# A change to a kernel

A Trainium2 kernel in raw Bass. Each change is traced through the code before it is run; then its result is given, and at the end why.

## The inputs

The reference program's inputs, by name, type and shape:

~~~text
L0_attn_hidden_states: float32 [4, 2048, 256]
L0_attn_Wq: float32 [256, 256]
L0_attn_bq: float32 [256]
L0_attn_Wk: float32 [256, 256]
L0_attn_bk: float32 [256]
L0_attn_Wv: float32 [256, 256]
L0_attn_bv: float32 [256]
L0_attn_Wproj: float32 [16, 256]
L0_attn_log_bandwidth: float32 [16]
L0_ffn_gate_w: float32 [256, 64]
L0_ffn_shared_gate_w: float32 [256, 1]
L0_ffn_shared_gate_up_w: float32 [256, 1024]
L0_ffn_shared_down_w: float32 [512, 256]
L0_ffn_expert_gate_up_w: float32 [64, 256, 256]
L0_ffn_expert_down_w: float32 [64, 128, 256]
~~~

## The kernel

This version passes the check below. Parts that the changes do not touch are left out, as marked.

~~~python
import concourse.bass as bass
from concourse import mybir
from contextlib import ExitStack
fp32 = mybir.dt.float32
u32 = mybir.dt.uint32
i32 = mybir.dt.int32
ALU = mybir.AluOpType
ACT = mybir.ActivationFunctionType
AX = mybir.AxisListType
NB, NT, C, H, D = 4, 2048, 256, 16, 16
KB = NT // 128
NE, CAP, TOPK = 64, 128, 8
NI, NS = 128, 512
TOK = NB * NT
NTILE = TOK // 128
NZB = 5
NTB = 8
VW = KB * C + 16
SLOTS = 256
def view(a, offset, dims):
    return bass.AP(a.tensor, a.offset + offset, [list(a.ap[0])] + [list(d) for d in dims])
def rows_at(blk):
    return 6 + 10 * blk
def route_at(blk):
    return 52 + 6 * blk
def shared_at(blk):
    return 76 + 22 * blk
def front_at(b, blk):
    return 8 + 26 * blk if b == 0 else 176 + 16 * blk
def timetable(b):
    pe, dv, ac, sy = [], [], [], []
    if b:
        p = b - 1
        for k in range(4):
            r = rows_at(k)
            sy += [(r - 3, "a", p, k), (r + 5, "x1", p, k), (r + 8, "h", p, k)]
            dv += [(r, "cst", p, k), (r + 2, "cn", p, k), (r + 4, "xst", p, k), (r + 6, "hn", p, k),
                   (r + 10, "hT", p, k), (r + 14, "lg", p, k)]
            ac += [(r + 10, "hT", p, k)]
            pe += [(r + 7, "hT", p, k, 0), (r + 7, "hT", p, k, 1), (r + 11, "lg", p, k)]
            r = route_at(k)
            dv += [(r, "rm", p, k), (r + 1, "re", p, k), (r + 5, "sc", p, k), (r + 5, "sm", p, k)]
            ac += [(r + 2, "ex", p, k)]
            pe += [(r + 2, "mT", p, k)]
            sy += [(r + 7, "cum", p, k), (r + 8, "w2", p, k)]
            r = shared_at(k)
            pe += [(r, "sT", p, k, 0), (r, "sT", p, k, 1)]
            dv += [(r + 3, "sT", p, k)]
            ac += [(r + 3, "sT", p, k)]
            for m in range(4):
                for up in range(2):
                    s = r + 4 + 2 * (2 * m + up)
                    pe += [(s, "gu", p, k, m, up)]
                    if up:
                        dv += [(s + 4, "gu", p, k, m)]
                    else:
                        ac += [(s + 3, "gu", p, k, m)]
            for i in range(2):
                s = r + 23 + 2 * i
                pe += [(s, "dn", p, k, i)]
                dv += [(s + 4, "dn", p, k, i)]
            sy += [(r + 30, "y", p, k)]
            sy += [((72, shared_at(0) + 5, shared_at(1) + 9, shared_at(2) + 9)[k], "hf", p, k)]
    if b + 1 < NB:
        f = b + 1
        for k in range(4):
            r = front_at(b, k)
            sy += [(r - 3 if k == 0 else front_at(b, k - 1) + 7, "x", f, k)]
            dv += [(r, "fst", f, k), (r + 2, "fn", f, k), (r + 6, "xT", f, k, 0), (r + 6, "xT", f, k, 1)]
            pe += [(r + 3, "xT", f, k, 0), (r + 3, "xT", f, k, 1)]
            for i in range(2):
                pe += [(r + 7 + i, "v", f, k, i)]
                dv += [(r + 10 + i, "v", f, k, i)]
            for j, s in enumerate((9, 11, 13, 14)):
                pe += [(r + s, "p", f, k, j)]
                dv += [(r + s + 3, "p", f, k, j)]
            pe += [(r + 17, "mx", f, k)]
            dv += [(r + 21, "mx", f, k)]
        r = front_at(b, 3)
        sy += [(r + 22, "zq", f)]
        pe += [(r + 22, "zT", f)]
        dv += [(r + 25, "nz", f)]
    zq_slot = front_at(b, 3) + 22
    for n in range(NZB, NB * H):
        if (n - NZB) // H == b:
            s = 64 * ((n - NZB) % H // 4) + 61 + (n - NZB) % 4
            sy += [(s if n // H == b else max(s, zq_slot + 1), "zb", n)]
    if b == 0:
        sy += [(12 + 14 * i, "zero", i) for i in range(NTILE // 4)]
    key = lambda e: e[0]
    return sorted(pe, key=key), sorted(dv, key=key), sorted(ac, key=key), sorted(sy, key=key)
def bank_uses():
    use, fills = {}, [0] * 8
    def take(unit, k):
        use[unit] = (k, fills[k])
        fills[k] += 1
    ring = 0
    for unit in front0_order():
        take(unit, ring % 7)
        ring += 1
    for q in range(16):
        for nn in range(4):
            take(("q", q, nn), nn)
        for t in range(4):
            take(("qt", q, t), 7)
    ring = 0
    for b in range(NB):
        for e in timetable(b)[0]:
            take(e[1:], 4 + ring % 3)
            ring += 1
    for unit in tail_order():
        take(unit, 4 + ring % 3)
        ring += 1
    take(("pv",), 7)
    for g in range(8):
        for i in range(2):
            take(("pk", g, i), 7)
    for n in range(NE):
        take(("et", n), n % 2)
        take(("eg", n), 2)
        take(("ed", n), 3)
    return use, fills
def front0_order():
    o = []
    for s in range(7):
        if s < 4:
            o += [("xT", 0, s, 0), ("xT", 0, s, 1)]
        if 1 <= s < 5:
            o += [("p", 0, s - 1, j) for j in range(4)]
        if 2 <= s < 6:
            o += [("mx", 0, s - 2)]
    o += [("zT", 0)]
    return o + [("v", 0, k, i) for k in range(4) for i in range(2)]
def gate_units(b, k):
    return [("gu", b, k, m, up) for m in range(4) for up in range(2)]
def tail_first():
    b = NB - 1
    o = [("hT", b, 0, 0), ("hT", b, 0, 1), ("hT", b, 1, 0), ("hT", b, 1, 1), ("lg", b, 0)]
    o += [("hT", b, 2, 0), ("hT", b, 2, 1), ("lg", b, 1), ("hT", b, 3, 0), ("hT", b, 3, 1), ("lg", b, 2), ("lg", b, 3)]
    g = gate_units(b, 0)
    o += g[0:4] + [("mT", b, 0)] + g[4:6] + [("mT", b, 1)] + g[6:8] + [("mT", b, 2)]
    return o + [("mT", b, 3), ("dn", b, 0, 0), ("dn", b, 0, 1)]
def tail_shared():
    b = NB - 1
    o = []
    for k in range(1, 4):
        o += gate_units(b, k) + [("dn", b, k, 0), ("dn", b, k, 1)]
    return o
def shared_in_step(n):
    o = tail_shared()
    return o[2 * (n + 1):2 * (n + 1) + 2]
def slots_in_step(n):
    if n % 8 == 3 and n // 8 + 2 < 8:
        return n // 8 + 2
    return None
def tail_order():
    o = tail_first() + [("fs", 0, 0), ("fs", 0, 1), ("fs", 1, 0), ("fs", 1, 1)]
    for n in range(-1, NE + 1):
        g = slots_in_step(n)
        if g is not None:
            o += [("fs", g, 0), ("fs", g, 1)]
        o += shared_in_step(n)
    return o
class Pace:
    def __init__(self, entries):
        self.entries, self.at = entries, 0
    def due(self, slot):
        o = []
        while self.at < len(self.entries) and self.entries[self.at][0] <= slot:
            o.append(self.entries[self.at][1:])
            self.at += 1
        return o
class Count:
    def __init__(self):
        self.n = 0
    def up(self, k=1):
        self.n += k
        return self.n
def build(nc, x, WqT, bq, WkT, bk, WvT, bv, WpT, lbw, gates_w, sgu_w, sdn_w, egu_w, edn_w, out):
    with ExitStack() as ctx:
        pe, act, dve, pool, sp = nc.tensor, nc.scalar, nc.vector, nc.gpsimd, nc.sync
        def sb(name, shape, dt=fp32):
            return ctx.enter_context(nc.sbuf_tensor(name, shape, dt))
        def dram(name, shape):
            return nc.dram_tensor(name, shape, fp32, kind="Internal").ap()
        def sem(name):
            return ctx.enter_context(nc.semaphore(name))
        ZQ = dram("zq_rows", (NB, H, H, 128))
        XH = dram("h_rows", (TOK + 128, C + NE))
        X1 = dram("x1_rows", (TOK, C))
        Y = [dram(f"y_rows{i}", (TOK + 128, C)) for i in range(2)]
        CUM = dram("cum_rows", (NE, NTILE, 128))
        TB = sb("TB", [128, NTB * NT])
        ZB = sb("ZB", [128, NZB * NT])
        V = [sb(f"V{i}", [128, VW]) for i in range(2)]
        ctxn = sb("ctxn", [128, KB, C])
        scr = sb("scr", [128, 4096])
        BD = sb("BD", [128, 16, 128])
        wq_sb = sb("wq_sb", [128, 2, C])
        wk_sb = sb("wk_sb", [128, 2, C])
        wv_sb = sb("wv_sb", [128, 2, C])
        wg_sb = sb("wg_sb", [128, 2, NE + 1])
        wsgu = sb("wsgu", [128, 2, 2 * NS])
        wsdn = sb("wsdn", [128, 4, C])
# ... lines 205 to 217 left out
        zero = sb("zero", [128, 320])
        Lg = sb("Lg", [128, KB, NE + 1])
        sg = sb("sg", [128, KB])
        carry = sb("carry", [NE, 1])
        scol = sb("scol", [128, 1])
        scoli = sb("scoli", [128, 1], i32)
        ps = [ctx.enter_context(nc.psum_tensor(f"ps{i}", [128, 512], fp32)) for i in range(8)]
        full = [sem(f"full{k}") for k in range(8)]
        empty = [sem(f"empty{k}") for k in range(8)]
        use, _ = bank_uses()
        s_abs, s_bump, s_grp = sem("s_abs"), sem("s_bump"), sem("s_grp")
        q_zb = [sem(f"q_zb{i}") for i in range(NZB)]
        q_w, q_ffw, q_zero = sem("q_w"), sem("q_ffw"), sem("q_zero")
        s_bd, s_const, s_zero, s_pad, s_sp, s_b = (sem(n) for n in ("s_bd", "s_const", "s_zero", "s_pad", "s_sp", "s_b"))
        s_v, s_p, s_a = sem("s_v"), sem("s_p"), sem("s_a")
        s_fmv, s_frs, s_fn = sem("s_fmv"), sem("s_frs"), sem("s_fn")
        s_cmv, s_crs, s_cn = sem("s_cmv"), sem("s_crs"), sem("s_cn")
        s_xmv, s_xrs, s_h = sem("s_xmv"), sem("s_xrs"), sem("s_h")
        s_omv, s_ors = sem("s_omv"), sem("s_ors")
        s_xs = sem("s_xs")
        q_x = [sem(f"q_x{i}") for i in range(4)]
        q_a = [sem(f"q_a{i}") for i in range(4)]
        q_x1 = [sem(f"q_x1{i}") for i in range(4)]
        q_h = [sem(f"q_h{i}") for i in range(4)]
        q_zq, q_hf, q_y, q_zy = sem("q_zq"), sem("q_hf"), sem("q_y"), sem("q_zy")
        s_e, s_ex, s_w0, s_sm, s_wn = sem("s_e"), sem("s_ex"), sem("s_w0"), sem("s_sm"), sem("s_wn")
        q_cum = [sem(f"q_cum{i}") for i in range(4)]
        q_w2 = [sem(f"q_w2{i}") for i in range(4)]
        xT_v = x.rearrange("b (k i p) c -> b k p i c", p=128, i=4)
        X1v = X1.rearrange("(n i p) c -> n p i c", p=128, i=4)
        XHv = XH[0:TOK, :].rearrange("(n i p) c -> n p i c", p=128, i=4)
        Yv = [y_[0:TOK, :].rearrange("(n i p) c -> n p i c", p=128, i=4) for y_ in Y]
        outv = out.rearrange("b (k i p) c -> (b k) p i c", p=128, i=4)
        T0, S0 = TB[:, 0:1], scr[:, 0:1]
        Zs = view(Lg[:, 0, 0:1], 0, [[128, 4], [1, 128]])
        def x_in(b, k):
            return ctxn[:, 4 * k:4 * k + 4, :] if b == 0 else view(S0, 0, [[256, 4], [1, 256]])
        def xT_of(b, k):
            return view(S0, 1024 * (k if b == 0 else 1), [[512, 2], [1, 512]])
        def qk_of(b, k):
            return view(T0, 8192 + 2048 * k, [[512, 4], [1, 512]]) if b == 0 else view(S0, 2048, [[512, 4], [1, 512]])
        last = NB - 1
        def x_of(b, k):
            return view(T0, 1024 * k, [[256, 4], [1, 256]]) if b == last else view(S0, 3072, [[256, 4], [1, 256]])
        def h_of(b, k):
            return view(T0, 4096 + 1024 * k, [[256, 4], [1, 256]]) if b == last else view(S0, 0, [[256, 4], [1, 256]])
        def hT_of(b, k):
            return view(S0, 1024 * (k if b == last else 1), [[512, 2], [1, 512]])
        def act_of(b):
            return view(T0, 0, [[512, 4], [1, 512]]) if b == last else view(S0, 2048, [[512, 4], [1, 512]])
        def y_of(b):
            return view(T0, 2048, [[256, 4], [1, 256]]) if b == last else view(S0, 0, [[256, 4], [1, 256]])
        def routing(b, k):
            base, o = (T0, 8192 + 1344 * k) if b == last else (S0, 1024 + 1344 * (k % 2))
            b64 = (TB if b == last else scr)[0:NE, 0:1]
            return (view(base, o, [[64, 4], [1, 64]]), view(base, o + 256, [[64, 4], [1, 64]]),
                    view(base, o + 512, [[65, 4], [1, 65]]), view(base, o + 772, [[8, 4], [1, 8]]),
                    view(base, o + 804, [[1, 4]]), view(base, o + 808, [[1, 4]]), view(b64, o + 812, [[1, 512]]))
        def tile_entry(n):
            return n + n // 64
        def group_done(n):
            if n // 4 % 16 == 15:
                k, m = use["q", n // 64, 3]
                return full[k], m + 1
            return s_grp, 15 * (n // 64) + n // 4 % 16 + 1
        def entry_free(e):
            if e < 0:
                k, m = use["mx", 0, 3]
                return full[k], m + 1
            if e % 65 == 64:
                k, m = use["qt", e // 65, 3]
                return full[k], m + 1
            return group_done(e - e // 65)
        def tile(e):
            return TB[:, (e % NTB) * NT:(e % NTB + 1) * NT]
        def zrow(n):
            return ZB[:, (n % NZB) * NT:(n % NZB + 1) * NT]
        CS = view(ctxn[:, 0, 0:1], 0, [[128, 32], [1, 128]])
        hit = view(V[0][:, 0:1], 0, [[128, 32], [1, 128]])
        E0 = V[1][:, 0:1]
        idx2 = view(E0, 2304, [[1, NE]]).bitcast(i32)
        off, tf, ta = [view(E0, 2368 + 64 * i, [[1, NE]]) for i in range(3)]
        iof = view(E0, 2560, [[1, 128]])
        ioi = view(E0, 2688, [[1, 128]]).bitcast(i32)
        shift = view(E0, 2816, [[1, 128]])
        pick = view(E0, 2944, [[1, 2]])
        nsc, sc8 = view(E0, 2946, [[1, 1]]), view(E0, 2947, [[1, 1]])
        prev_c = view(E0, 2976, [[1, 32]])
        GC = view(E0, 3008, [[128, 4], [1, 128]])
        t2_ = view(E0, 3520, [[128, 4], [1, 128]])
        order = [32 * (g % 2) + 8 * (g // 2) + i for g in range(8) for i in range(8)]
        NX = 6
        AHEAD = NX - 2
        q_ew = [sem(f"q_ew{i}") for i in range(NX)]
        q_xe = [sem(f"q_xe{i}") for i in range(NX)]
        q_sc = [sem(f"q_sc{i}") for i in range(2)]
        s_iota, s_shift, s_pick, s_hit, s_idx = (sem(n) for n in ("s_iota", "s_shift", "s_pick", "s_hit", "s_idx"))
        s_es, s_end = sem("s_es"), sem("s_end")
        q_cs, q_px = sem("q_cs"), sem("q_px")
        W1 = TB[:, 0:1]
        WX = 8192
        wgu = [view(W1, WX + 768 * i, [[256, 2], [1, 256]]) for i in range(NX)]
        wdn = [view(W1, WX + 768 * i + 512, [[1, 256]]) for i in range(NX)]
        xe = [view(W1, WX + 4608 + 320 * i, [[1, 320]]) for i in range(NX)]
        ye = [view(E0, 256 * i, [[1, 256]]) for i in range(NX)]
        xeT = [view(E0, 1536 + 256 * i, [[128, 2], [1, 128]]) for i in range(2)]
        ae = [view(E0, 2048 + 128 * i, [[1, 128]]) for i in range(2)]
        x1s = [view(ZB[:, 0:1], 1024 * i, [[256, 4], [1, 256]]) for i in range(10)]
        def chain_of(n):
            return n % 2 if n >= 14 else 1
        def added_before(n):
            return sum(chain_of(i) == chain_of(n) for i in range(n))
        NF = 5
        NG = NTILE // 4
        q_f = [sem(f"q_f{i}") for i in range(NF)]
        q_o = [sem(f"q_o{i}") for i in range(NF)]
        s_fs, s_nm, s_fa, s_fo = sem("s_fs"), sem("s_nm"), sem("s_fa"), sem("s_fo")
        yt = [[view(a_, o + 1024 * c, [[256, 4], [1, 256]]) for c in range(3)]
              for a_, o in [(T0, 4096 * i) for i in range(4)] + [(S0, 0)]]
        nm = [view(V[1][:, 0:1], 4 * i, [[1, 4]]) for i in range(NF)]
        def fetched(n):
            s = n % NF
            return 16 * sum(3 if i >= len(x1s) else 2 for i in range(s, n + 1, NF))
        def sync_program():
            for k in range(4):
                sp.dma_start(x_in(0, k), xT_v[0, k]).then_inc(q_x[k], 16)
            sp.wait_ge(s_bd, 1)
            for h in (1, 3, 5, 7):
                sp.dma_start(BD[16 * h:16 * h + 16, :, 16 * h:16 * h + 16], WpT).then_inc(q_w, 16)
# ... lines 347 to 349 left out
            sp.wait_ge(s_zero, 1)
            sp.dma_start(XH[TOK:TOK + 128, :], zero[:, 0:C + NE]).then_inc(q_zero, 16)
            sp.dma_start(Y[0][TOK:TOK + 128, :], zero[:, 0:C]).then_inc(q_zero, 16)
            sync_stage("zq", 0)
            for n in range(NZB):
                sync_stage("zb", n)
            for b in range(NB):
                pace = Pace(timetable(b)[3])
                for e in pace.due(SLOTS + 64):
                    sync_stage(*e)
            sync_tail()
        def sync_stage(what, b, k=0):
            if what == "zb":
                n, src_b, g = b, b // H, b % H
                if n >= NZB:
                    o = n - NZB
                    sp.wait_ge(s_abs, 256 * (o // H) + 64 * (o % H // 4) + 60 + o % 4 + 1)
                sp.wait_ge(q_zq, 32 * (src_b + 1))
                src = bass.AP(ZQ.tensor, ZQ[src_b].offset + g * 128, [[0, 128], [H * 128, H], [1, 128]])
                sp.dma_start(zrow(n).rearrange("p (h u) -> p h u", u=128), src).then_inc(q_zb[n % NZB], 16)
            elif what == "zero":
                sp.dma_start(Yv[1][b], view(zero[:, 0:1], 0, [[0, 4], [1, 256]])).then_inc(q_zy, 16)
            elif what == "x":
                if k:
                    kk, m = use["xT", b, k - 1, 1]
                    sp.wait_ge(full[kk], m + 1)
                elif b == 1:
                    kk, m = use["v", 0, 3, 1]
                    sp.wait_ge(full[kk], m + 1)
                else:
                    sp.wait_ge(q_y, 64 * (b - 1))
                sp.dma_start(x_in(b, k), xT_v[b, k]).then_inc(q_x[k], 16)
            elif what == "zq":
                kk, m = use["mx", b, 3]
                sp.wait_ge(empty[kk], m + 1)
                for i in range(2):
                    dst = bass.AP(ZQ.tensor, ZQ[b].offset + i * 8 * H * 128, [[128, 128], [1, 128]])
                    sp.dma_start(dst, Zs[:, i, :]).then_inc(q_zq, 16)
            elif what == "a":
                if b == last:
                    sp.wait_ge(*group_done(1023))
                elif k == 0:
                    kk, m = use["mx", b + 1, 3]
                    sp.wait_ge(full[kk], m + 1)
                else:
                    sp.wait_ge(q_x1[k - 1], 16 * (b + 1))
                    sp.wait_ge(s_h, 4 * b + k)
                sp.dma_start(x_of(b, k), xT_v[b, k]).then_inc(q_a[k], 16)
# ... lines 398 to 427 left out
        def sync_expert(n):
            s = n % NX
            if n >= NX:
                k, m = use["ed", n - NX]
                sp.wait_ge(full[k], m + 1)
            sp.dma_start(wgu[s], egu_w[order[n]].rearrange("(k p) f -> p k f", p=128)).then_inc(q_ew[s], 16)
            sp.dma_start(wdn[s], edn_w[order[n]]).then_inc(q_ew[s], 16)
        def sync_tail():
            b = last
            for k in range(4):
                sync_stage("a", b, k)
            for k in range(4):
                sync_stage("x1", b, k)
                sync_stage("h", b, k)
            for k in range(4):
                sync_stage("cum", b, k)
                sync_stage("w2", b, k)
            sync_stage("y", b, 0)
            for k in range(4):
                sp.wait_ge(q_cum[k], 64)
            for h in range(2):
                sp.dma_start(CS[64 * h:64 * h + 64], CUM[32 * h:32 * h + 32].rearrange("e i t -> i e t")).then_inc(q_cs, 16)
            for k in range(4):
                sp.wait_ge(q_x1[k], 64)
                sp.wait_ge(q_w2[k], 64)
            sp.wait_ge(s_abs, 1024)
            for n in range(AHEAD):
                sync_expert(n)
            for i in range(len(x1s)):
                sp.dma_start(x1s[i], X1v[i]).then_inc(q_px, 16)
            ys = {12: 1, 17: 2, 22: 3}
            done = 1
            for n in range(-1, NE + 1):
                if 0 <= n and n + AHEAD < NE:
                    sync_expert(n + AHEAD)
                if done < 4 and ("dn", b, done, 1) in shared_in_step(n - 2):
                    sync_stage("y", b, done)
                    done += 1
            sp.wait_ge(q_y, 256)
            sp.wait_ge(q_zy, 256)
            for n in range(NF):
                sync_load(n)
            for n in range(NG):
                sp.wait_ge(s_fo, n + 1)
                sp.dma_start(outv[n], yt[n % NF][0]).then_inc(q_o[n % NF], 16)
                if n + NF < NG:
                    sync_load(n + NF)
            for s in range(NF):
                sp.wait_ge(q_o[s], 16 * len(range(s, NG, NF)))
            sp.wait_ge(q_zero, 32)
        def sync_load(n):
            s = n % NF
            if n < NF:
                for c in range(2):
                    sp.wait_ge(q_sc[c], 16 * sum(chain_of(i) == c for i in range(NE)))
                k, m = use["ed", NE - 1]
                sp.wait_ge(full[k], m + 1)
            else:
                sp.wait_ge(q_o[s], 16 * (n // NF))
            for c in range(2):
                sp.dma_start(yt[s][c], Yv[c][n]).then_inc(q_f[s], 16)
            if n >= len(x1s):
                sp.dma_start(yt[s][2], X1v[n]).then_inc(q_f[s], 16)
        def flip(unit, src4, c):
            k, m = use[unit]
            for i in range(4):
                ins = pe.transpose(ps[k][:, 128 * i:128 * i + 128], src4[:, i, 128 * c:128 * c + 128], ident[:, :])
            ins.then_inc(full[k], 1)
        def tensor_stage(what, b, k=0, i=0, up=0):
# ... lines 497 to 501 left out
            if what == "xT":
                pe.wait_ge(s_fn, 4 * b + k + 1)
                if b == 0 and k == 0:
                    pe.wait_ge(s_const, 2)
                flip(unit, x_in(b, k), i)
# ... lines 507 to 541 left out
            elif what == "sT":
                pe.wait_ge(q_hf, 16 * (4 * b + k + 1))
                flip(unit, h_of(b, k), i)
            elif what == "lg":
                for c in range(2):
                    kk, mm = use["hT", b, k, c]
# ... lines 548 to 554 left out
            elif what == "mT":
# ... lines 556 to 559 left out
                ins.then_inc(full[bank], 1)
            elif what == "gu":
                for c in range(2):
                    kk, mm = use["hT" if b == last else "sT", b, k, c]
# ... lines 564 to 568 left out
            elif what == "dn":
                kk, mm = use["gu", b, k, 3, 1]
                pe.wait_ge(empty[kk], mm + 1)
                for t in range(2):
# ... lines 573 to 577 left out
        def tensor_quad_out(q, t):
            kk, mm = use["q", q, t]
            k, m = use["qt", q, t]
            pe.wait_ge(empty[kk], mm + 1)
            if m:
                pe.wait_ge(empty[k], m)
            cT = tile(65 * q + 64)
            for i in range(4):
                ins = pe.transpose(ps[k][:, 128 * i:128 * i + 128], cT[:, 512 * t + 128 * i:512 * t + 128 * i + 128], ident[:, :])
            ins.then_inc(full[k], 1)
        def tensor_program():
            for unit in front0_order():
                tensor_stage(*unit)
            for b in range(NB):
                pace = Pace(timetable(b)[0])
                kk, mm = use["v", b, 3, 1]
                pe.wait_ge(empty[kk], mm + 1)
                if b == 0:
                    pe.wait_ge(s_pad, 1)
                for n in range(0, SLOTS, 4):
                    q, kb = 4 * b + n // 64, n // 4 % 16
                    for s in range(4):
                        if q and n % 64 == 0:
                            tensor_quad_out(q - 1, s)
                        for e in pace.due(n + s):
                            tensor_stage(*e)
                    for nn in range(4):
                        if kb == 0:
                            k, m = use["q", q, nn]
                            if m:
                                pe.wait_ge(empty[k], m)
                        for j in range(4):
                            if nn == 0:
                                pe.wait_ge(s_bump, 256 * b + n + j + 1)
                            o = kb * C + (4 * (q % 4) + j) * D
                            ins = pe.matmul(ps[nn][32 * j:32 * j + 32, :], V[b % 2][:, o:o + 32],
                                            tile(tile_entry(256 * b + n + j))[:, 512 * nn:512 * nn + 512],
                                            start=(kb == 0), stop=(kb == KB - 1))
                        if kb == KB - 1:
                            ins.then_inc(full[nn], 1)
                        elif nn == 3:
                            ins.then_inc(s_grp, 1)
                for e in pace.due(SLOTS + 64):
                    tensor_stage(*e)
            for t in range(4):
                tensor_quad_out(15, t)
            tensor_tail()
        def tensor_slots(g):
            h, c = g % 2, g // 2
            rows_ = slice(64 * h, 64 * h + 64)
            for i in range(2):
# ... lines 629 to 635 left out
                for j in range(4):
                    e_ = 8 * c + 4 * i + j
                    a = pe.matmul(ps[k][:, 128 * j:128 * j + 128], hit[rows_, e_, :], CS[rows_, e_, :], start=True, stop=True)
                    d = pe.matmul(ps[7][:, 2 * (e0 + j):2 * (e0 + j) + 2], hit[rows_, e_, :], pick[rows_, :], start=True, stop=True)
                a.then_inc(full[k], 1)
                d.then_inc(full[7], 1)
# ... lines 642 to 679 left out
                    kk, mm = use["eg", e]
                    pe.wait_ge(empty[k], m)
                    pe.wait_ge(empty[kk], mm + 1)
                    pe.matmul(ps[k][:, 0:256], ae[e % 2], wdn[e % NX], start=True, stop=True).then_inc(full[k], 1)
        def scalar_stage(what, b, k=0, m=0):
            if what in ("xT", "hT", "sT"):
                bank, u = use[what, b, k, 1]
                act.wait_ge(full[bank], u + 1)
                if what == "hT" and b != last:
                    kk, mm = use[("lg", b, k - 1) if k else ("p", b + 1, 3, 3)]
                    act.wait_ge(full[kk], mm + 1)
                if what == "sT":
                    kk, mm = use[("gu", b, k - 1, 3, 1) if k else ("lg", b, 3)]
                    act.wait_ge(full[kk], mm + 1)
                    if k == 0:
                        for i in range(4):
                            act.wait_ge(q_w2[i], 16 * (b + 1))
                            act.wait_ge(q_cum[i], 16 * (b + 1))
                dst = (xT_of if what == "xT" else hT_of)(b, k)
                act.activation(dst[:, 1, :], ps[bank][:, :], ACT.Copy).then_inc(empty[bank], 1)
            elif what == "p":
                bank, u = use["p", b, k, m]
# ... lines 702 to 705 left out
            elif what == "ex":
                act.wait_ge(s_e, 4 * b + k + 1)
                E4 = routing(b, k)[2]
                act.activation(E4, E4, ACT.Exp).then_inc(s_ex, 1)
            elif what == "gu":
                bank, u = use["gu", b, k, m, 0]
                act.wait_ge(full[bank], u + 1)
                if k and m == 0:
                    kk, mm = use["dn", b, k - 1, 1]
                    act.wait_ge(full[kk], mm + 1)
                elif m == 0 and b != last:
                    for i in range(4):
                        act.wait_ge(q_w2[i], 16 * (b + 1))
# ... lines 719 to 724 left out
        def scalar_program():
# ... lines 726 to 729 left out
            act.dma_start(bkc[:, :], bk).then_inc(q_w, 16)
            act.dma_start(bvb[:, :], bass.AP(bv.tensor, bv.offset, [[0, 128], [1, C]])).then_inc(q_w, 16)
            act.dma_start(bb[:, :], bass.AP(lbw.tensor, lbw.offset, [[0, 128], [1, H]])).then_inc(q_w, 16)
            act.wait_ge(s_bd, 1)
            for h in (0, 2, 4, 6):
# ... lines 735 to 747 left out
            for b in range(NB):
# ... lines 749 to 751 left out
                for n in range(SLOTS):
                    head = 16 * b + 4 * (n // 64) + n % 4
                    kb, g = n // 4 % 16, head % H
                    for e in pace.due(n - 1):
                        scalar_stage(*e)
                    if kb == 0:
                        act.wait_ge(q_zb[head % NZB], 16 * (head // NZB + 1))
                    e = tile_entry(256 * b + n)
                    if e >= 4:
                        act.wait_ge(*entry_free(e - NTB))
                    act.activation(tile(e), zrow(head), ACT.Abs, bias=nzk[b % 2][:, kb * H + g:kb * H + g + 1],
                                   scale=1.0).then_inc(s_abs, 1)
                for e in pace.due(SLOTS + 64):
                    scalar_stage(*e)
            scalar_tail()
        def scalar_tail():
            b = last
            for k in range(4):
                scalar_stage("hT", b, k)
            scalar_stage("gu", b, 0, 0)
            scalar_stage("gu", b, 0, 1)
            scalar_stage("gu", b, 0, 2)
            scalar_stage("gu", b, 0, 3)
            for k in range(4):
                scalar_stage("ex", b, k)
            for n in range(-1, NE + 1):
                if n >= 0:
                    for unit in shared_in_step(n - 1):
                        if unit[0] == "gu" and unit[4] == 0:
                            scalar_stage("gu", b, unit[2], unit[3])
                if 0 <= n < NE:
                    k, m = use["eg", n]
# ... lines 784 to 796 left out
            for n in range(NG):
                act.wait_ge(s_nm, n + 1)
                for i in range(4):
                    ins = act.activation(yt[n % NF][0][:, i, :], yt[n % NF][0][:, i, :], ACT.Identity,
                                         bias=nm[n % NF][:, i:i + 1], scale=1.0)
                ins.then_inc(s_fa, 1)
        def vector_stats(s, src4, done, v):
            for i in range(4):
                ins = dve.bn_stats(st6[s][:, i, :], src4[:, i, :])
            ins.then_inc(s_v, 1)
            dve.wait_ge(s_v, v.up())
            for i in range(4):
                ins = dve.bn_aggr(mv[s][:, i, :], st6[s][:, i, :])
            ins.then_inc(done, 1)
        def vector_norm(s, dst4, src4):
            for i in range(4):
                ins = dve.tensor_scalar(dst4[:, i, :], src4[:, i, :], mv[s][:, i, 0:1], rs[s][:, i:i + 1],
                                        ALU.subtract, ALU.mult)
            return ins
        def vector_stage(v, what, b, k=0, i=0):
            if what == "fst":
                dve.wait_ge(q_x[k], 16 * (b + 1))
                vector_stats(k, x_in(b, k), s_fmv, v)
            elif what == "fn":
                dve.wait_ge(s_frs, 4 * b + k + 1)
                vector_norm(k, x_in(b, k), x_in(b, k)).then_inc(s_fn, 1)
            elif what == "xT":
                bank, u = use["xT", b, k, i]
                dve.wait_ge(full[bank], u + 1)
                if b and (k or b > 1):
                    kk, mm = use[("p", b, k - 1, 3) if k else ("gu", b - 2, 3, 3, 1)]
                    dve.wait_ge(full[kk], mm + 1)
                elif b:
                    kk, mm = use["v", 0, 3, 1]
                    dve.wait_ge(full[kk], mm + 1)
                dve.tensor_copy(xT_of(b, k)[:, i, :], ps[bank][:, :]).then_inc(empty[bank], 1)
            elif what == "v":
                bank, u = use["v", b, k, i]
                dve.wait_ge(full[bank], u + 1)
                if b >= 2:
                    dve.wait_ge(*group_done(256 * (b - 1) - 1))
                o = (4 * k + 2 * i) * C
                dve.tensor_tensor(view(V[b % 2][:, o:o + 1], 0, [[256, 2], [1, 256]]),
                                  view(ps[bank][:, 0:1], 0, [[256, 2], [1, 256]]),
                                  view(bvb[:, 0:1], 0, [[0, 2], [1, 256]]), ALU.add).then_inc(empty[bank], 1)
            elif what == "p":
                bank, u = use["p", b, k, i]
                dve.wait_ge(full[bank], u + 1)
                if b and k:
                    kk, mm = use["mx", b, k - 1]
                    dve.wait_ge(full[kk], mm + 1)
                elif b > 1:
# ... lines 849 to 853 left out
            elif what == "mx":
                bank, u = use["mx", b, k]
                dve.wait_ge(full[bank], u + 1)
                if b == 1 and k == 0:
                    dve.wait_ge(q_zq, 32)
                dve.tensor_copy(Zs[:, :, 32 * k:32 * k + 32],
# ... lines 860 to 886 left out
                        kk, mm = use["hT", b, k - 1, 1]
                    else:
                        kk, mm = use["xT", b + 1, 3, 1]
                    dve.wait_ge(full[kk], mm + 1)
                vector_norm(k, h_of(b, k), x_of(b, k)).then_inc(s_h, 1)
            elif what in ("hT", "sT"):
                bank, u = use[what, b, k, 0]
                dve.wait_ge(full[bank], u + 1)
                if what == "hT" and b != last:
                    kk, mm = use[("lg", b, k - 1) if k else ("p", b + 1, 3, 3)]
                    dve.wait_ge(full[kk], mm + 1)
                if what == "sT":
                    kk, mm = use[("gu", b, k - 1, 3, 1) if k else ("lg", b, 3)]
                    dve.wait_ge(full[kk], mm + 1)
                    if k == 0:
                        for j in range(4):
                            dve.wait_ge(q_w2[j], 16 * (b + 1))
                            dve.wait_ge(q_cum[j], 16 * (b + 1))
                dve.tensor_copy(hT_of(b, k)[:, 0, :], ps[bank][:, :]).then_inc(empty[bank], 1)
            elif what == "lg":
                bank, u = use["lg", b, k]
                dve.wait_ge(full[bank], u + 1)
                if b != last and k == 0:
                    dve.wait_ge(q_zq, 32 * (b + 2))
                    kk, mm = use["zT", b + 1]
# ... lines 912 to 914 left out
            elif what == "rm":
                R4, M4, E4, mx, sm, sg4, cm = routing(b, k)
                kk, mm = use["lg", b, k]
                dve.wait_ge(empty[kk], mm + 1)
                if b != last and k < 2:
                    for j in range(4):
                        dve.wait_ge(q_x1[j], 16 * (b + 1))
                    dve.wait_ge(s_h, 4 * b + 4)
                    kk, mm = use["lg", b, 3]
                    dve.wait_ge(full[kk], mm + 1)
                elif b != last:
# ... lines 926 to 953 left out
            elif what == "sm":
# ... lines 955 to 963 left out
                v.up()
            elif what == "gu":
                bank, u = use["gu", b, k, i, 1]
                dve.wait_ge(full[bank], u + 1)
                kk, mm = use["gu", b, k, i, 0]
                dve.wait_ge(empty[kk], mm + 1)
                a = act_of(b)
                dve.tensor_tensor(a[:, i, :], a[:, i, :], ps[bank][:, :], ALU.mult).then_inc(empty[bank], 1)
            elif what == "dn":
                bank, u = use["dn", b, k, i]
                dve.wait_ge(full[bank], u + 1)
                dve.wait_ge(s_v, v.n)
                if b != last and k < 3:
                    kk, mm = use["sT", b, k + 1, 1]
                    dve.wait_ge(full[kk], mm + 1)
# ... lines 979 to 991 left out
        def vector_quad_copy(q, t):
            bank, u = use["q", q, t]
            dve.wait_ge(full[bank], u + 1)
            e = 65 * q + 64
            dve.wait_ge(*entry_free(e - NTB))
            dve.tensor_copy(tile(e)[:, 512 * t:512 * t + 512], ps[bank][:, :]).then_inc(empty[bank], 1)
        def vector_quad_scale(q, t):
            bank, u = use["qt", q, t]
            b = q // 4
            dve.wait_ge(full[bank], u + 1)
            dve.wait_ge(s_b, 4)
            if b:
                dve.wait_ge(s_xs, 4 * b)
            dve.tensor_tensor(view(ctxn[:, 0, 0:1], 4 * t * C + 64 * (q % 4), [[C, 4], [16, 4], [1, 16]]),
                              view(ps[bank][:, 0:1], 0, [[128, 4], [32, 4], [1, 16]]),
                              view(sB[:, 4 * (q % 4):4 * (q % 4) + 1], 0, [[0, 4], [1, 4], [0, 16]]),
                              ALU.mult).then_inc(empty[bank], 1)
        def vector_quad_out(q, step):
            if step < 4:
                vector_quad_copy(q, step)
            if step:
                vector_quad_scale(q, step - 1)
        def vector_program():
            v = Count()
            dve.memset(carry[:, :], 0.0).then_inc(s_v, 1)
            v.up()
            dve.memset(V[0][:, KB * C:VW], 0.0)
            dve.memset(V[1][:, KB * C:VW], 0.0).then_inc(s_pad, 1)
            dve.memset(zero[:, :], 0.0).then_inc(s_zero, 1)
            vector_stage(v, "fst", 0, 0)
            vector_stage(v, "fst", 0, 1)
            vector_stage(v, "fn", 0, 0)
            vector_stage(v, "fst", 0, 2)
            vector_stage(v, "fn", 0, 1)
            vector_stage(v, "fst", 0, 3)
            vector_stage(v, "fn", 0, 2)
            vector_stage(v, "xT", 0, 0, 0)
# ... lines 1029 to 1035 left out
            dve.wait_ge(s_b, 3)
            dve.tensor_scalar(bt[:, 0, :], bb[:, :], -float(NT), None, ALU.mult).then_inc(s_v, 1)
            dve.wait_ge(s_v, v.up())
            dve.reciprocal(sB[:, :], bt[:, 0, :]).then_inc(s_b, 1)
# ... lines 1040 to 1051 left out
            for b in range(NB):
                pace = Pace(timetable(b)[1])
                for n in range(SLOTS):
                    q = 4 * b + n // 64
                    if q and n % 64 < 5:
                        vector_quad_out(q - 1, n % 64)
                    for e in pace.due(n):
                        vector_stage(v, *e)
                    g = 4 * (q % 4) + n % 4
                    T = tile(tile_entry(256 * b + n))
# ... lines 1062 to 1068 left out
        def vector_hits(c, v):
            for i in range(2):
                sl = slice(8 * c + 4 * i, 8 * c + 4 * i + 4)
                s4 = view(iof, 0, [[0, 4], [1, 128]])
                end = view(CS[:, sl, 127:128], 0, [[128, 4], [0, 128]])
                dve.tensor_tensor(hit[:, sl, :], s4, view(prev_c, 8 * c + 4 * i, [[1, 4], [0, 128]]), ALU.is_ge)
                dve.wait_ge(s_hit, 2 * c + i)
                dve.tensor_tensor(t2_, s4, end, ALU.is_lt).then_inc(s_v, 1)
                dve.wait_ge(s_v, v.up())
                dve.tensor_tensor(hit[:, sl, :], hit[:, sl, :], t2_, ALU.mult).then_inc(s_hit, 1)
        def vector_slots(g, v):
            h, c = g % 2, g // 2
# ... lines 1081 to 1099 left out
        def vector_tail(v):
# ... lines 1101 to 1106 left out
            for k in range(4):
                vector_stage(v, "hn", b, k)
                vector_stage(v, "hT", b, k)
                if k:
                    vector_stage(v, "lg", b, k - 1)
            vector_stage(v, "lg", b, 3)
            for k in range(4):
# ... lines 1114 to 1125 left out
            vector_stage(v, "dn", b, 0, 1)
            dve.wait_ge(*group_done(1023))
            for h in range(2):
                dve.tensor_scalar(pick[64 * h:64 * h + 64, 0:1], scol[64 * h:64 * h + 64, :], 128.0,
# ... lines 1130 to 1179 left out
        def vector_sum(n, v):
            s = n % NF
            dve.wait_ge(q_f[s], fetched(n))
            dve.tensor_tensor(yt[s][0], yt[s][0], yt[s][1], ALU.add).then_inc(s_fs, 1)
            dve.wait_ge(s_fs, n + 1)
            vector_stats(s, yt[s][0], s_omv, v)
        def pool_rstd(s, moments, n, done, p):
            pool.wait_ge(moments, n)
            pool.tensor_scalar(ve[s][:, :], view(mv[s][:, 0, 1:2], 0, [[2, 4]]), 1e-5, None, ALU.add).then_inc(s_p, 1)
            pool.wait_ge(s_p, p.up())
            pool.tensor_tensor(rs[s][:, :], ve[s][:, :], mhalf[:, 0:4], ALU.pow).then_inc(done, 1)
        def pool_route(b, k):
            R4, M4, E4, mx, sm, sg4, cm = routing(b, k)
            pool.wait_ge(s_ex, 4 * b + k + 1)
            pool.tensor_tensor(R4, E4[:, :, 0:64], M4, ALU.mult).then_inc(s_w0, 1)
            pool.wait_ge(s_sm, 4 * b + k + 1)
            pool.tensor_tensor(R4, R4, view(sm, 0, [[1, 4], [0, 64]]), ALU.mult).then_inc(s_wn, 1)
        def pool_program():
# ... lines 1198 to 1227 left out
            for k in range(4):
                pool_rstd(k, s_xmv, 4 * b + k + 1, s_xrs, p)
            pool.wait_ge(*group_done(1023))
            pool.iota(ioi, pattern=[[1, 128]], base=0, channel_multiplier=0).then_inc(s_p, 1)
            pool.wait_ge(s_p, p.up())
# ... lines 1233 to 1254 left out
            for n in range(NG):
# ... lines 1256 to 1260 left out
                if n >= NF:
                    pool.wait_ge(s_fa, n - NF + 1)
                pool.wait_ge(s_ors, n + 1)
                pool.tensor_scalar(nm[s], view(mv[s][:, 0, 0:1], 0, [[2, 4]]), -1.0, None, ALU.mult).then_inc(s_nm, 1)
        def pool_gather(n):
            s = n % NX
            pool.wait_ge(s_idx, 2 * (n // 8) + 2)
            if n >= NX:
                k, m = use["ed", n - NX]
                pool.wait_ge(empty[k], m + 1)
            pool.indirect_dma_start(xe[s], None, XH, bass.IndirectOffsetOnAxis(
                ap=idx2[:, order[n]:order[n] + 1].bitcast(u32), axis=0)).then_inc(q_xe[s], 16)
# ... lines 1273 to 1290 left out
_A = 'L0_attn_'
_F = 'L0_ffn_'
def kernel(**inputs):
# ... lines 1294 to 1311 left out
    for n, a in lay.items():
        a = _np.ascontiguousarray(a)
        arrays["in_" + n] = a
        args.append(nc.dram_tensor("in_" + n, a.shape, _mybir.dt.from_np(a.dtype), kind="ExternalInput").ap())
    out = nc.dram_tensor("out_0", (4, 2048, 256), _mybir.dt.float32, kind="ExternalOutput").ap()
# ... lines 1317 to 1320 left out
~~~

## The check

Each version is built for the chip and then run in the instruction-level simulator with its race detector on. The run must end, and the outputs must be finite and agree with the reference within bounds. A version can fail by a data race, a semaphore race, a deadlock, NaN or inf, wrong values, a read of memory that it has not written, or a refusal by the build. The simulator fills memory that was never written with NaN and refuses most reads of bytes that still belong to an earlier tile. The race detector takes semaphore waits and drains, with what follows from them, as order. Queue order serves between TensorE's matmuls and transposes, except in the row-tile case below; on another engine it does not order a compute instruction's write after an earlier compute instruction's read, whatever the distance. It also counts as data races, when nothing orders them, two engines on one PSUM bank and 32-partition quadrant, reads included; two matmuls from different row tiles of one tiling mode into one bank and quadrant; and two Pool instructions in which different Q7 cores both read or both write the same 16 partitions, the cores being counted from each operand's start partition. A wait on an engine's compute instruction covers its earlier compute instructions. Most reads of SBUF or PSUM bytes last written under another tensor's name are refused, padding included.

## Change 1, to the kernel above

~~~diff
--- before.py
+++ after.py
@@ -13,7 +13,7 @@
 NI, NS = 128, 512
 TOK = NB * NT
 NTILE = TOK // 128
-NZB = 5
+NZB = 7
 NTB = 8
 VW = KB * C + 16
 SLOTS = 256
@@ -24,9 +24,9 @@
 def route_at(blk):
     return 52 + 6 * blk
 def shared_at(blk):
-    return 76 + 22 * blk
+    return 76 + 21 * blk
 def front_at(b, blk):
-    return 8 + 26 * blk if b == 0 else 176 + 16 * blk
+    return 8 + 26 * blk if b == 0 else 174 + 15 * blk
 def timetable(b):
     pe, dv, ac, sy = [], [], [], []
     if b:
@@ -69,8 +69,9 @@
             dv += [(r, "fst", f, k), (r + 2, "fn", f, k), (r + 6, "xT", f, k, 0), (r + 6, "xT", f, k, 1)]
             pe += [(r + 3, "xT", f, k, 0), (r + 3, "xT", f, k, 1)]
             for i in range(2):
-                pe += [(r + 7 + i, "v", f, k, i)]
-                dv += [(r + 10 + i, "v", f, k, i)]
+                pe += [(r + 7 + 9 * i, "v", f, k, i)]
+                dv += [(r + 10 + 9 * i, "v", f, k, i)]
+                sy += [(r + 11 + 9 * i, "vs", f, k, i)]
             for j, s in enumerate((9, 11, 13, 14)):
                 pe += [(r + s, "p", f, k, j)]
                 dv += [(r + s + 3, "p", f, k, j)]
@@ -78,6 +79,7 @@
             dv += [(r + 21, "mx", f, k)]
         r = front_at(b, 3)
         sy += [(r + 22, "zq", f)]
+        sy += [(196 + 4 * kb, "vl", f, kb) for kb in range(KB)]
         pe += [(r + 22, "zT", f)]
         dv += [(r + 25, "nz", f)]
     zq_slot = front_at(b, 3) + 22
@@ -186,13 +188,15 @@
         def sem(name):
             return ctx.enter_context(nc.semaphore(name))
         ZQ = dram("zq_rows", (NB, H, H, 128))
+        VD = dram("v_rows", (TOK, C))
         XH = dram("h_rows", (TOK + 128, C + NE))
         X1 = dram("x1_rows", (TOK, C))
         Y = [dram(f"y_rows{i}", (TOK + 128, C)) for i in range(2)]
         CUM = dram("cum_rows", (NE, NTILE, 128))
         TB = sb("TB", [128, NTB * NT])
         ZB = sb("ZB", [128, NZB * NT])
-        V = [sb(f"V{i}", [128, VW]) for i in range(2)]
+        V = sb("V", [128, VW])
+        vst = sb("vst", [128, 2, C])
         ctxn = sb("ctxn", [128, KB, C])
         scr = sb("scr", [128, 4096])
         BD = sb("BD", [128, 16, 128])
@@ -227,6 +231,8 @@
         use, _ = bank_uses()
         s_abs, s_bump, s_grp = sem("s_abs"), sem("s_bump"), sem("s_grp")
         q_zb = [sem(f"q_zb{i}") for i in range(NZB)]
+        q_vs = [sem(f"q_vs{i}") for i in range(2)]
+        q_vl = [sem(f"q_vl{i}") for i in range(2)]
         q_w, q_ffw, q_zero = sem("q_w"), sem("q_ffw"), sem("q_zero")
         s_bd, s_const, s_zero, s_pad, s_sp, s_b = (sem(n) for n in ("s_bd", "s_const", "s_zero", "s_pad", "s_sp", "s_b"))
         s_v, s_p, s_a = sem("s_v"), sem("s_p"), sem("s_a")
@@ -244,6 +250,7 @@
         q_cum = [sem(f"q_cum{i}") for i in range(4)]
         q_w2 = [sem(f"q_w2{i}") for i in range(4)]
         xT_v = x.rearrange("b (k i p) c -> b k p i c", p=128, i=4)
+        VDv = VD.rearrange("(n i p) c -> n p i c", p=128, i=4)
         X1v = X1.rearrange("(n i p) c -> n p i c", p=128, i=4)
         XHv = XH[0:TOK, :].rearrange("(n i p) c -> n p i c", p=128, i=4)
         Yv = [y_[0:TOK, :].rearrange("(n i p) c -> n p i c", p=128, i=4) for y_ in Y]
@@ -293,8 +300,8 @@
         def zrow(n):
             return ZB[:, (n % NZB) * NT:(n % NZB + 1) * NT]
         CS = view(ctxn[:, 0, 0:1], 0, [[128, 32], [1, 128]])
-        hit = view(V[0][:, 0:1], 0, [[128, 32], [1, 128]])
-        E0 = V[1][:, 0:1]
+        hit = view(V[:, 0:1], 0, [[128, 32], [1, 128]])
+        E0 = ZB[:, 5 * NT:5 * NT + 1]
         idx2 = view(E0, 2304, [[1, NE]]).bitcast(i32)
         off, tf, ta = [view(E0, 2368 + 64 * i, [[1, NE]]) for i in range(3)]
         iof = view(E0, 2560, [[1, 128]])
@@ -334,7 +341,7 @@
         s_fs, s_nm, s_fa, s_fo = sem("s_fs"), sem("s_nm"), sem("s_fa"), sem("s_fo")
         yt = [[view(a_, o + 1024 * c, [[256, 4], [1, 256]]) for c in range(3)]
               for a_, o in [(T0, 4096 * i) for i in range(4)] + [(S0, 0)]]
-        nm = [view(V[1][:, 0:1], 4 * i, [[1, 4]]) for i in range(NF)]
+        nm = [view(E0, 4 * i, [[1, 4]]) for i in range(NF)]
         def fetched(n):
             s = n % NF
             return 16 * sum(3 if i >= len(x1s) else 2 for i in range(s, n + 1, NF))
@@ -358,15 +365,15 @@
                 for e in pace.due(SLOTS + 64):
                     sync_stage(*e)
             sync_tail()
-        def sync_stage(what, b, k=0):
+        def sync_stage(what, b, k=0, i=0):
             if what == "zb":
                 n, src_b, g = b, b // H, b % H
                 if n >= NZB:
                     o = n - NZB
                     sp.wait_ge(s_abs, 256 * (o // H) + 64 * (o % H // 4) + 60 + o % 4 + 1)
                 sp.wait_ge(q_zq, 32 * (src_b + 1))
-                src = bass.AP(ZQ.tensor, ZQ[src_b].offset + g * 128, [[0, 128], [H * 128, H], [1, 128]])
-                sp.dma_start(zrow(n).rearrange("p (h u) -> p h u", u=128), src).then_inc(q_zb[n % NZB], 16)
+                src = bass.AP(ZQ.tensor, ZQ[src_b].offset + g * NT, [[0, 128], [1, NT]])
+                sp.dma_start(zrow(n), src).then_inc(q_zb[n % NZB], 16)
             elif what == "zero":
                 sp.dma_start(Yv[1][b], view(zero[:, 0:1], 0, [[0, 4], [1, 256]])).then_inc(q_zy, 16)
             elif what == "x":
@@ -383,8 +390,17 @@
                 kk, m = use["mx", b, 3]
                 sp.wait_ge(empty[kk], m + 1)
                 for i in range(2):
-                    dst = bass.AP(ZQ.tensor, ZQ[b].offset + i * 8 * H * 128, [[128, 128], [1, 128]])
+                    dst = bass.AP(ZQ.tensor, ZQ[b].offset + i * 8 * 128, [[128, 8], [NT, H], [1, 128]])
                     sp.dma_start(dst, Zs[:, i, :]).then_inc(q_zq, 16)
+            elif what == "vs":
+                kk, m = use["v", b, k, i]
+                sp.wait_ge(empty[kk], m + 1)
+                sp.dma_start(VDv[4 * b + k][:, 2 * i:2 * i + 2, :], vst[:, :, :]).then_inc(q_vs[i], 16)
+            elif what == "vl":
+                sp.wait_ge(*group_done(256 * (b - 1) + 192 + 4 * k + 3))
+                for j in range(2):
+                    sp.wait_ge(q_vs[j], 64 * b)
+                sp.dma_start(V[:, k * C:k * C + C], VD[NT * b + 128 * k:NT * b + 128 * k + 128, :]).then_inc(q_vl[k // 8], 16)
             elif what == "a":
                 if b == last:
                     sp.wait_ge(*group_done(1023))
@@ -590,9 +606,9 @@
                 tensor_stage(*unit)
             for b in range(NB):
                 pace = Pace(timetable(b)[0])
-                kk, mm = use["v", b, 3, 1]
-                pe.wait_ge(empty[kk], mm + 1)
                 if b == 0:
+                    kk, mm = use["v", b, 3, 1]
+                    pe.wait_ge(empty[kk], mm + 1)
                     pe.wait_ge(s_pad, 1)
                 for n in range(0, SLOTS, 4):
                     q, kb = 4 * b + n // 64, n // 4 % 16
@@ -601,6 +617,8 @@
                             tensor_quad_out(q - 1, s)
                         for e in pace.due(n + s):
                             tensor_stage(*e)
+                    if b and n in (0, 32):
+                        pe.wait_ge(q_vl[n // 32], 128 * b)
                     for nn in range(4):
                         if kb == 0:
                             k, m = use["q", q, nn]
@@ -610,7 +628,7 @@
                             if nn == 0:
                                 pe.wait_ge(s_bump, 256 * b + n + j + 1)
                             o = kb * C + (4 * (q % 4) + j) * D
-                            ins = pe.matmul(ps[nn][32 * j:32 * j + 32, :], V[b % 2][:, o:o + 32],
+                            ins = pe.matmul(ps[nn][32 * j:32 * j + 32, :], V[:, o:o + 32],
                                             tile(tile_entry(256 * b + n + j))[:, 512 * nn:512 * nn + 512],
                                             start=(kb == 0), stop=(kb == KB - 1))
                         if kb == KB - 1:
@@ -686,7 +704,7 @@
                 bank, u = use[what, b, k, 1]
                 act.wait_ge(full[bank], u + 1)
                 if what == "hT" and b != last:
-                    kk, mm = use[("lg", b, k - 1) if k else ("p", b + 1, 3, 3)]
+                    kk, mm = use[("lg", b, k - 1) if k else ("v", b + 1, 3, 1)]
                     act.wait_ge(full[kk], mm + 1)
                 if what == "sT":
                     kk, mm = use[("gu", b, k - 1, 3, 1) if k else ("lg", b, 3)]
@@ -824,7 +842,7 @@
                 bank, u = use["xT", b, k, i]
                 dve.wait_ge(full[bank], u + 1)
                 if b and (k or b > 1):
-                    kk, mm = use[("p", b, k - 1, 3) if k else ("gu", b - 2, 3, 3, 1)]
+                    kk, mm = use[("v", b, k - 1, 1) if k else ("gu", b - 2, 3, 3, 1)]
                     dve.wait_ge(full[kk], mm + 1)
                 elif b:
                     kk, mm = use["v", 0, 3, 1]
@@ -833,10 +851,12 @@
             elif what == "v":
                 bank, u = use["v", b, k, i]
                 dve.wait_ge(full[bank], u + 1)
-                if b >= 2:
-                    dve.wait_ge(*group_done(256 * (b - 1) - 1))
                 o = (4 * k + 2 * i) * C
-                dve.tensor_tensor(view(V[b % 2][:, o:o + 1], 0, [[256, 2], [1, 256]]),
+                if b and i:
+                    dve.wait_ge(q_vs[0], 16 * (4 * (b - 1) + k + 1))
+                elif b and (k or b > 1):
+                    dve.wait_ge(q_vs[1], 16 * (4 * (b - 1) + k))
+                dve.tensor_tensor(vst[:, :, :] if b else view(V[:, o:o + 1], 0, [[256, 2], [1, 256]]),
                                   view(ps[bank][:, 0:1], 0, [[256, 2], [1, 256]]),
                                   view(bvb[:, 0:1], 0, [[0, 2], [1, 256]]), ALU.add).then_inc(empty[bank], 1)
             elif what == "p":
@@ -893,7 +913,7 @@
                 bank, u = use[what, b, k, 0]
                 dve.wait_ge(full[bank], u + 1)
                 if what == "hT" and b != last:
-                    kk, mm = use[("lg", b, k - 1) if k else ("p", b + 1, 3, 3)]
+                    kk, mm = use[("lg", b, k - 1) if k else ("v", b + 1, 3, 1)]
                     dve.wait_ge(full[kk], mm + 1)
                 if what == "sT":
                     kk, mm = use[("gu", b, k - 1, 3, 1) if k else ("lg", b, 3)]
@@ -1015,8 +1035,7 @@
             v = Count()
             dve.memset(carry[:, :], 0.0).then_inc(s_v, 1)
             v.up()
-            dve.memset(V[0][:, KB * C:VW], 0.0)
-            dve.memset(V[1][:, KB * C:VW], 0.0).then_inc(s_pad, 1)
+            dve.memset(V[:, KB * C:VW], 0.0).then_inc(s_pad, 1)
             dve.memset(zero[:, :], 0.0).then_inc(s_zero, 1)
             vector_stage(v, "fst", 0, 0)
             vector_stage(v, "fst", 0, 1)
~~~

### Trace

1. The diff, hunk by hunk.
- `NZB` 5 to 7: size of `ZB`, `q_zb` count, `zrow`, `zb` slots.
- `shared_at` step 21; `front_at` for b>0 becomes 174+15·blk.
- `v` units move to r+7+9i (PE) and r+10+9i (DVE); new SP `vs` at r+11+9i.
- New SP `vl` at 196+4·kb.
- New DRAM `VD`; one `V`; new `vst` [128,2,256].
- New semaphores `q_vs`, `q_vl`; view `VDv`.
- `hit` on `V`; `E0` and `nm` at `ZB` column 5·NT.
- `sync_stage` gains `i`; `zb` reads `ZQ` contiguously; `zq` writes with a 3-dim pattern.
- `vs` and `vl` bodies.
- PE: the wait on `v b 3 1` stays for b=0 only; new `q_vl` waits; matmul reads `V`.
- ACT `hT`, DVE `xT`, DVE `hT`: waits move from `p` to `v` units.
- DVE `v`: `group_done` wait removed, `q_vs` waits added, output `vst` for b>0.
- One pad memset with `s_pad`.

2. Space. `ZB` grows 40960 to 57344 bytes, `V` shrinks 32896 to 16448, `vst` adds 2048: net +1984 bytes a partition. Printed tensors: 65536+57344+16448+2048+16384+16384+8192+6144+520+8192+4096+1280+4160+76 = 206804. The Trainium skill, page "SBUF — State Buffer", gives about 208 KiB usable, leaving about 6,000 bytes. Lines 205 to 217 are left out, so the total cannot be formed.

3. Do `zq` and `zb` agree on the layout? Partition p of half i now lands at i·1024 + (p//16)·128 + (p%16)·2048. Formerly it was row i·128+p, that is h = 8i+p//16, g = p%16. The new address is g·2048 + h·128, and `zb` reads `g * NT` for 2048 elements, in order h, u. For i=1, p=127 the end is 1024+896+30720+128 = 32768, the size of `ZQ[b]`. Both sides count 128·128 elements. The contents match.

4. The `zrow` ring with 7 slots. Heads 0 to 6 load first. Head 7 reuses slot 0 and waits `s_abs` ≥ 61, the last Abs of head 0 (n=60). ACT waits `16 * (head // NZB + 1)` = 32 on `q_zb[0]`. In b=0, head 16 has o=9, slot 190, after `zq` at 108, so `q_zq` ≥ 64 is reachable.

5. Is `vst` overwritten during a store? `v(1,0,0)` has no wait, as the first writer. `vs(1,0,0)` waits `empty` of that unit, raised by the add. `v(1,0,1)` waits `q_vs[0]` ≥ 16; `v(1,1,0)` waits `q_vs[1]` ≥ 16; `v(1,3,1)` waits `q_vs[0]` ≥ 64; `v(2,0,0)` waits `q_vs[1]` ≥ 64. Each write follows completion of the previous store, and one store per semaphore is in flight. In b=0, r = 8, 34, 60, 86; the stores sit at 19/28, 45/54, 71/80, 97/106, each before the DVE slot that needs it (27, 44, 53, ...).

6. Is `V` overwritten under a matmul? `vl(f,k)` waits `group_done(256*(f-1)+192+4k+3)`. For f=1, k=0: n=195, `s_grp` ≥ 15·3+1 = 46, group kb=0 of quad 3. For k=15 it is `full[3]` of quad 3. With q%4=3, j=3, o = 256·kb+240, so group kb also reads 16 columns of block kb+1. Those readers of block k are groups k−1 and k, both covered by the wait on group k. The pad columns 4096 to 4111 are untouched by `vl`.

7. Does PE read `V` after the reload? At n=0 it waits `q_vl[0]` ≥ 128·b, eight loads for blocks 0 to 7; at n=32 (kb=8) `q_vl[1]` ≥ 128·b. In quad 0 the largest reach is 256·kb+80, inside the block. The full count of 128 stands for all eight loads. This replaces the removed wait on `v b 3 1`.

8. Moved waits on the `scr` region at 1024. The last PE reader of `xT_of(f,k)` is now `v(f,k,1)` at r+16, after `p` at r+14. DVE `xT(f,k+1)` waits on it: for b=1, PE slot 190 against DVE slot 195. The `hT` waits name `v(b+1,3,1)`, issued in the previous batch's timetable. These follow the new last reader.

9. The tighter `shared_at`, b=1: r = 76, 97, 118, 139. `y(0,0)` at 106 ties with `hf(0,2)` at 97+9 = 106, and `y(0,1)` with `hf(0,3)` at 127. The sort is stable and `y` is appended in an earlier k, so the earlier order holds. The `hf` and `y` bodies are left out. `y(0,3)` at 169 precedes `x(2,0)` at 171, which waits `q_y` ≥ 64. PE order around 94 to 103 is `gu`, `sT`, `sT`, `dn`, `dn`, `gu`, `gu`, with drains at DVE 98, 100, 103 and ACT 100; no cycle appears there.

10. Can `vl` meet `sp.wait_ge(q_vs[j], 64 * b)`? Both `vs` and `vl` are issued by SP in slot order, and a wait stops the SP stream. The Trainium skill, page "DMA: Bandwidth & Descriptors", states that a semaphore wait happens on the issuing sequencer before dispatch. For timetable 0 (f=1) all eight stores are at slots ≤ 106, before `vl` at 196; 64 is reached on both semaphores.

11. Timetable 1 (f=2): r = 174, 189, 204, 219. `vs(2,k,0)` sits at 185, 200, 215, 230; `vs(2,k,1)` at 194, 209, 224, 239. `vl(2,0)` sits at 196, after `x(2,2)`, which ties at 189+7 and was appended first. By then `q_vs[0]` = 64+16 = 80 and `q_vs[1]` = 80. `vl(2,0)` passes `s_grp` ≥ 15·7+1 = 106 and then waits `q_vs[0]` ≥ 128. The only increments of `q_vs[0]` come from `vs`, and the three missing ones are at 200, 215 and 230, later in the same SP program. SP never issues them.

12. What follows. DVE `v(2,1,1)` at slot 208 waits `q_vs[0]` ≥ 16·(4+1+1) = 96 and stops at 80. `x(2,3)` at 211 is never issued. The per-slot DVE lines are left out, but PE in any case needs `q_vl[0]` ≥ 256 at b=2, n=0, and it stays at 128. The stall does not depend on timing.

13. The tail. `x1s` covers `ZB` columns 0 to 10239; `E0` starts at 10240 and reaches 10240+4032, inside 14336. Its writes wait `group_done(1023)`, which follows the last Abs through `s_bump`. `nm` aliases `ye[0]` as before, both under `ZB`. None of this is reached.

14. Weighing. The self-wait of SP at `vl(2,0)` is certain on every schedule: 128 is demanded of `q_vs[0]` while 80 is the most it can hold. Batch 0 and batch 1 up to slot 196 show no unordered access in the printed lines. A refusal for space would come earlier, but the printed lines do not show it. The forecast is a deadlock late in batch 1.

Verdict before the run: it deadlocks (chance of passing: 2 in 100).

### Result

The version deadlocked.

~~~text
DeadlockException: Deadlock detected!
simulate(): machine quiescent with 25 timeline(s) still parked — deadlock:
  core 0 I-11552: parked on SemWait { wait: SyncWait { sync_type: semaphore, id: 118, ant_name: Some("s_grp"), wait_mode: sem_ge_imm, wait_value: Some(109), wait_reg: None }, receive_overhead_ns: 8 }
  core 0 I-15241: parked on SemWait { wait: SyncWait { sync_type: semaphore, id: 126, ant_name: Some("q_vs0"), wait_mode: sem_ge_imm, wait_value: Some(96), wait_reg: None }, receive_overhead_ns: 7 }
[cut]
~~~

## Trying a fix

Steps 11 and 12 found this: `q_vs0` at 96 is the wait of `v(2,1,1)`; `s_grp` at 109 fits ACT's tile wait at local slot 212. The message is cut before SP's wait. Each `vl` must wait only for the store holding its block.

~~~diff
--- before.py
+++ after.py
@@ -399,6 +399,5 @@
             elif what == "vl":
                 sp.wait_ge(*group_done(256 * (b - 1) + 192 + 4 * k + 3))
-                for j in range(2):
-                    sp.wait_ge(q_vs[j], 64 * b)
+                sp.wait_ge(q_vs[k // 2 % 2], 16 * (4 * (b - 1) + k // 4 + 1))
                 sp.dma_start(V[:, k * C:k * C + C], VD[NT * b + 128 * k:NT * b + 128 * k + 128, :]).then_inc(q_vl[k // 8], 16)
             elif what == "a":
~~~

Every `vl` now follows its own store in SP order: blocks 4 and 5 load at 212 and 216 after the store at 200, and blocks 14 and 15 at 252 and 256 after the one at 239. The `vst` waits chain the stores, so intermediate multiples of 16 name whole stores. Space is unchanged. The remaining risk is a fault hidden in batches 2 and 3 or in the moved tail buffers, where several lines are left out. Chance of passing: 86 in 100.

The patched version passed the check.

The pass confirms that the stall is gone and that no second fault shows in the later batches; no hunk was tested alone, and the patched version was not run on a chip. The patch cures the fault and gives up nothing of the change. "Each `vl` must wait only for the store holding its block" is too strict: both stores of row tile `k // 4` stand before its loads, the later at 194, 209, 224 and 239 against 196, 212, 228 and 244.

## Why change 1 failed

The rule comes from the code: `vs` and `vl` share SP's instruction stream, so a `vl` wait cannot be met by a `vs` placed later in it. Before the change DVE wrote `V[b % 2]` directly and PE waited for DVE's `empty` count, so SP had no part in it. A chip would hang too (not run): the Trainium skill, "DMA: Bandwidth & Descriptors", puts the wait on the issuing sequencer.

The trace in hindsight. Step 11 decided it, and step 12 predicted the `q_vs0` wait of 96 that the message prints. The result settles the space doubt of steps 2 and 14: the build accepted the kernel. Step 9 rested on the left-out `hf` and `y` bodies, step 8 on the left-out PE `v` body, and step 13's "Its writes wait `group_done(1023)`" partly on left-out tail lines. The patched version leaves those lines unchanged and passes the check. The trace named no second fault and did not derive the `s_grp` wait of 109.

To carry over. When a semaphore wait, new or moved, stands on the only engine that issues that semaphore's increments, count the increments issued before the wait in program order against the value demanded. Do this for every batch whose timetable differs, since here batch 0 met the count and batch 1 did not.
